# A change to a kernel

A Trainium2 kernel in raw Bass for eight cores. Each change is traced through the code before it is run; then its result is given, and at the end why.

## The inputs

From the reference program:

~~~python
kernel_name = 'mk_decoder_preln_d1_seqx_r4_e43b97'
~~~

The reference program's inputs, by name, type and shape, before any split over the cores:

~~~text
x: float32 [16, 112, 512]
ctx_2048: float32 [16, 375, 512]
mask_BxS2_ik0: int32 [16, 375]
L0_attn_Wq: float32 [512, 512]
L0_attn_Wk: float32 [512, 512]
L0_attn_Wv: float32 [512, 512]
L0_attn_Wo: float32 [512, 512]
L0_attn_Wdown: float32 [32, 32]
L0_attn_Wup: float32 [32, 32]
L0_xattn_Wq: float32 [512, 512]
L0_xattn_bq: float32 [512]
L0_xattn_Wk: float32 [512, 512]
L0_xattn_bk: float32 [512]
L0_xattn_Wv: float32 [512, 512]
L0_xattn_bv: float32 [512]
L0_xattn_Wo: float32 [512, 512]
L0_xattn_bo: float32 [512]
L0_xattn_ln_gamma: float32 [512]
L0_xattn_ln_beta: float32 [512]
L0_xattn_residual_scale: float32 []
L0_ffn_W1: float32 [2048, 512]
L0_ffn_W2: float32 [512, 2048]
L0_ffn_W3: float32 [2048, 512]
~~~

## The kernel

This version passes the check below. Parts that the changes do not touch are left out, as marked.

~~~python
import math
from contextlib import ExitStack
import concourse.bass as bass
from concourse import mybir
F32 = mybir.dt.float32
F32R = mybir.dt.float32r
I32 = mybir.dt.int32
ALU = mybir.AluOpType
ACT = mybir.ActivationFunctionType
AX_X = mybir.AxisListType.X
CORES = 8
B, T, D = 16, 112, 512
NB = B // CORES
S = 375
H, DH = 16, 32
F = 2048
P = 128
KC = D // P
HQ = P // DH
PT = NB * T
QT = HQ * T
KT = 3
KP = S // KT
SE = S + 1
EPS = 1e-5
SCALE = float(DH) ** -0.5
CLIP = 50.0
TOP, BOTTOM = math.exp(CLIP), math.exp(-CLIP)
HC = 256
CHUNKS = F // HC
FT = F // P
HSCALE = float(F) ** -0.5
W2T = 4
PIECES = FT // W2T
UNITS = NB * HQ
TILES = NB * KT
HALF = CHUNKS // 2
WORK = [(0, c, None) for c in range(HALF)] + [(None, c, t) for c in range(HALF, CHUNKS) for t in range(2)] + [(1, c, None) for c in range(HALF)]
DONE = [(0, c) for c in range(HALF)] + [(None, c) for c in range(HALF, CHUNKS)] + [(1, c) for c in range(HALF)]
TURNS = [p for p, piece in enumerate(WORK) if piece[2] is None]
LEVELS = [(2, 0, 0), (2, 0, 1), (4, 0, 0), (2, None, 2), (2, None, 3), (4, None, 1), (8, 0, 0), (2, 1, 0), (2, 1, 1), (4, 1, 0), (8, 1, 0)]
QUADS = (0, 2, 1, 3)
SLOT = {"wk": 7, "wv": 1, "ctx0": 2, "xk": 3, "ctx1": 4, "wo": 6, "xv": 5, "xo": 0, "f0": 1, "f1": 3, "f2": 6, "f3": 2, "f4": 7, "f5": 4,
        "f6": 5, "f7": 0, "g0": 7, "g1": 4, "g2": 5, "g3": 0}
SPLITS = list(SLOT)
SLOTS = 8
FREE = {"xq": (("k_ready", 2),), "xo": (("q_ready", 2),), "f0": (("v_ready", 2),), "f1": (("ck_ready", 8),), "f2": (("y1_ready", 2),),
        "f3": (("cv_ready", 3),), "f4": (("cq_ready", 2),), "f5": (("cv_ready", 6),), "f6": (("cv_ready", 6),),
        "f7": (("y2_ready", 2),), "g0": (("rows_ready", HALF + 2),), "g1": (("rows_ready", HALF + 4),),
        "g2": (("rows_ready", HALF + 6),), "g3": (("rows_ready", HALF + 8),)}
LATE_HI = {2: (("f5", 0),), 3: (("f5", 1),), 4: (("f6", 0),), 5: (("f6", 1),), 6: (("f7", 0), ("f7", 1)), 7: (("g0", 0),), 8: (("g0", 1),),
           9: (("g1", 0),), 10: (("g1", 1),), 11: (("g2", 0),), 12: (("g2", 1),), 13: (("g3", 0),), 14: (("g3", 1),)}
LATE_LO = {3: (("f5", 0), ("f5", 1)), 4: (("f6", 0),), 5: (("f6", 1),), 6: (("f7", 0), ("f7", 1)), 7: (("g0", 0),), 8: (("g0", 1),),
           9: (("g1", 0),), 10: (("g1", 1),), 11: (("g2", 0),), 12: (("g2", 1),)}
ROW_PARTS = ("wo",)
WARM = (15, 1, 3)
def split_count(name, half):
    return 2 * SPLITS.index(name) + half + 1
def level_count(width, j, n):
    return 2 * LEVELS.index((width, j, n)) + 2
def tokens(j):
    return slice(0, PT) if j is None else slice(j * T, (j + 1) * T)
def f32(ap):
    return ap.bitcast(F32)
def three_pass(pe, out, w, m, start, stop, **kind):
    pe.matmul(out, w[0], m[0], start=start, stop=False, **kind)
    pe.matmul(out, w[0], m[1], start=False, stop=False, **kind)
    return pe.matmul(out, w[1], m[0], start=False, stop=stop, **kind)
def both(pair, *index):
    return [part[index] for part in pair]
SEMS = ("zeroed padded ones_done consts_done ident_in diag_in blocks_done had_in small_in wide_in bo_in "
        "stats_done aggr_done veps_done rstd_done xn_done xt_ready x32_done wq_hi wq_lo xt_hi_done xt_lo_done "
        "folds_ready folds_done split_hi split_lo "
        "k_ready ks_done q_ready qraw_done qf_ready qs_done v_ready v_done "
        "ck_ready ck_done cv_ready cv_done "
        "sc_ready mx_done sub_done exp_done sum_done rtotal_done norm_done pt_ready pt_done av_ready oraw_done "
        "of_ready ot_hi_done ot_lo_done y1_ready x1_done "
        "cq_ready q2_done cs_ready clip_done cexp_done cav_ready "
        "rz_done on_done bo_done cot_hi cot_lo y2_ready ystats_done yaggr_done ysc_step yg_done xb_done x2_done "
        "mask_step rs_step gamma_done rows_ready rsilu_done rhf_done turned ht_done hd_ready odd_done near_step "
        "fly_step hid_hi_done hid_lo_done y3_ready out_ready out_done").split()
def build(nc, dram):
    with ExitStack() as scope:
        home = {}
        cursor = [nc.sbuf_base]
        def sb(name, shape, dt=F32):
            home[name] = -(-cursor[0] // 32) * 32
            cursor[0] = home[name] + 4 * math.prod(shape[1:])
            return nc.alloc_sbuf_tensor_at(name, shape, dt, offset=home[name])
        def over(name, first, at, shape, dt=F32):
            return nc.alloc_sbuf_tensor_at(name, shape, dt, offset=home[first] + 4 * at)
        def sem(name):
            return scope.enter_context(nc.semaphore(name))
        s = {n: sem(n) for n in SEMS}
        x_in = [sem(f"x_in_{j}") for j in range(NB)]
        arrived = {(n, h): sem(f"in_{n}_{h}") for n in SPLITS + ["xq"] for h in range(2)}
        wq_in = [sem(f"in_wq_{c}") for c in range(KC)]
        slots = [[sb(f"slot{n}_{part}", [P, KC * D], F32R) for part in ("hi", "lo")] for n in range(SLOTS)]
        raw = [over(f"raw{n}", f"slot{n}_lo", 0, [P, KC * D]) for n in range(SLOTS)]
        xq = raw[7][:].rearrange("p (c d) -> p c d", c=KC)
        x = sb("x", [T, NB, D])
        xn = sb("xn", [T, NB, D])
        xt = [sb(f"xt_{part}", [P, KC, PT], F32R) for part in ("hi", "lo")]
        ident = sb("ident", [P, P])
        had = sb("had", [P, P])
        fold_q, fold_v = sb("fold_q", [P, P]), sb("fold_v", [P, P])
        gamma, beta = sb("gamma", [T, D]), sb("beta", [T, D])
        bv = sb("bv", [KP, D])
        ones = sb("ones", [KP, T])
        eps, minus_half = sb("eps", [P, NB]), sb("minus_half", [P, NB])
        bq, bk = sb("bq", [P, KC]), sb("bk", [P, KC])
        mask, maskf, bound = sb("mask", [KP, TILES], I32), sb("maskf", [KP, TILES]), sb("bound", [KP, TILES])
        rs, rs2 = sb("rs", [P, 1]), sb("rs2", [P, 1])
        st, mv = sb("st", [T, NB, 6]), sb("mv", [T, NB, 2])
        veps, rstd = sb("veps", [T, NB]), sb("rstd", [T, NB])
        yst, ymv, ysc = sb("yst", [T, NB, 6]), sb("ymv", [T, NB, 2]), sb("ysc", [T, NB, 2])
        mx = sb("mx", [T, 2, KC])
        total, rtotal = sb("total", [T, 2, KC]), sb("rtotal", [T, 2, KC])
        blocks = sb("blocks", [DH, 2, DH])
        fence, fence_act = sb("fence", [1, 1]), sb("fence_act", [1, 1])
        stage = sb("stage", [P, 13888])
        k2 = stage[:, 0:NB * KC * SE].rearrange("p (j c s) -> p j c s", j=NB, c=KC)
        v2 = stage[0:KP, 3008:3008 + TILES * D].rearrange("p (j k d) -> p j k d", j=NB, k=KT)
        x32 = stage[:, 6080:6080 + KC * PT].rearrange("p (c n) -> p c n", c=KC)
        q2 = stage[:, 6976:6976 + KC * PT].rearrange("p (c n) -> p c n", c=KC)
        oraw = stage[:, 6976:6976 + NB * QT].rearrange("p (j n) -> p j n", j=NB)
        ks, qs, qraw = (stage[:, at:at + KC * PT].rearrange("p (c n) -> p c n", c=KC) for at in (7872, 8768, 9664))
        e = stage[0:T, 9664:9664 + 4 * QT].rearrange("t (b c q) -> t b c q", b=4, c=KC)
        e2 = stage[0:KP, 7872:7872 + 2 * HQ * QT].rearrange("p (b h n) -> p b h n", b=2, h=HQ)
        pt = stage[0:T, 11456:11456 + 2 * QT].rearrange("t (b n) -> t b n", b=2)
        down_bd, up_bd = stage[:, 11456:11456 + P], stage[:, 11456 + P:11456 + 2 * P]
        v = stage[0:T, 12352:12352 + NB * D].rearrange("t (j d) -> t j d", j=NB)
        rz = stage[:, 12352:12352 + 2 * PT].rearrange("p (b h t) -> p b h t", b=2, h=2)
        on = stage[:, 12800:12800 + 2 * PT].rearrange("p (b h t) -> p b h t", b=2, h=2)
        bo = stage[0:T, 13376:13376 + D]
        fly = [stage[:, n * FT * PT:(n + 1) * FT * PT].rearrange("p (f t) -> p f t", f=FT) for n in range(2)]
        hid = [over("hid_hi", "stage", 2 * FT * PT, [P, FT, PT], F32R), over("hid_lo", "stage", FT * PT, [P, FT, PT], F32R)]
        rows_h = stage[0:T, 10752:10752 + 2 * HC].rearrange("t (i n) -> t i n", n=HC)
        gs = stage[0:T, 11264:11264 + 2 * HC].rearrange("t (b n) -> t b n", b=2)
        gc = stage[:, 11264:11264 + 2 * HC].rearrange("p (b n) -> p b n", b=2)[:, :, 0:PT]
        ht = stage[:, 11776:11776 + 2 * PT].rearrange("p (b n) -> p b n", b=2)
        bank = [scope.enter_context(nc.psum_tensor(f"bank{n}", [P, 512], F32)) for n in range(8)]
        def out_bank(j, pair):
            return bank[4 + 2 * j + pair]
        def weight(name):
            return [part[:].rearrange("p (c d) -> p c d", c=KC) for part in slots[SLOT[name]]]
        def context(n):
            return [part[:, 0:KC * SE].rearrange("p (c s) -> p c s", c=KC) for part in slots[SLOT[f"ctx{n}"]]]
        def chunk(c):
            return [part[:].rearrange("p (two c d) -> p c two d", two=2, c=KC) for part in slots[SLOT[f"f{c}"]]]
        def halves(name, half):
            src = raw[SLOT[name]]
            if name[:3] == "ctx":
                r = slice(2 * half, 2 * half + 2)
                return [a[:, 0:KC * SE].rearrange("p (c s) -> p c s", c=KC)[:, r, 0:S] for a in [src] + slots[SLOT[name]]]
            r = slice(half * KC * D // 2, (half + 1) * KC * D // 2)
            return [a[:, r] for a in [src] + slots[SLOT[name]]]
        block = scope.enter_context(nc.Block())
        @block.sync
        def _(sp):
            def load(name, parts=range(2)):
                for sem_name, value in FREE.get(name, ()):
                    sp.wait_ge(s[sem_name], value)
                for half in parts:
                    if name in ROW_PARTS:
                        src = dram[name].rearrange("(h r) (m n) -> r h m n", h=HQ, m=KC)
                        dst = raw[SLOT[name]][:].rearrange("p (h n) -> p h n", h=HQ)
                        two = slice(2 * half, 2 * half + 2)
                        for mt in range(KC):
                            sp.dma_start(dst[DH * mt:DH * (mt + 1), two], src[:, two, mt]).then_inc(arrived[name, half], 16)
                    elif name[:3] == "ctx":
                        src = dram[name].rearrange("p (c s) -> p c s", c=KC)[:, 2 * half:2 * half + 2]
                        sp.dma_start(halves(name, half)[0], src).then_inc(arrived[name, half], 16)
                    else:
                        n = KC * D // 2
                        dst = raw[7 if name == "xq" else SLOT[name]][:, half * n:(half + 1) * n]
                        sp.dma_start(dst, dram[name][:, half * n:(half + 1) * n]).then_inc(arrived[name, half], 16)
            for j in range(NB):
# ... lines 179 to 193 left out
            load("xv")
            sp.dma_start(bv[:], dram["bv"].to_broadcast([KP, D])).then_inc(s["wide_in"], 16)
            load("xq")
            load("xo")
# ... lines 198 to 208 left out
        def _(pool):
            inverted = [0]
            def inverse_deviation(r, j):
                inverted[0] += 1
                pool.wait_ge(s["aggr_done"], NB * r + j + 1)
                pool.tensor_tensor(veps[:, j:j + 1], mv[:, j, 1:2], eps[0:T, j:j + 1], ALU.add).then_inc(s["veps_done"], 1)
                pool.wait_ge(s["veps_done"], inverted[0])
                pool.tensor_tensor(rstd[:, j:j + 1], veps[:, j:j + 1], minus_half[0:T, j:j + 1], ALU.pow).then_inc(s["rstd_done"], 1)
            def normalise(u):
                pool.wait_ge(s["rtotal_done"], u + 1)
                pool.tensor_tensor(e[:, u % 4], e[:, u % 4], rtotal[:, u % 2].unsqueeze(2).to_broadcast([T, KC, T]),
                                   ALU.mult).then_inc(s["norm_done"], 1)
            def delta_scale(j):
                pool.wait_ge(s["yaggr_done"], j + 1)
                pool.tensor_scalar(ysc[:, j, 0:1], ymv[:, j, 1:2], rs2[0:T], EPS, ALU.mult, ALU.add).then_inc(s["ysc_step"], 1)
                pool.wait_ge(s["ysc_step"], 2 * j + 1)
                pool.tensor_tensor(ysc[:, j, 1:2], ysc[:, j, 0:1], minus_half[0:T, 0:1], ALU.pow).then_inc(s["ysc_step"], 1)
            def add_beta(j):
                pool.tensor_tensor(x[:, j], x[:, j], beta[:], ALU.add).then_inc(s["xb_done"], 1)
            pool.memset(ones[:], 1.0).then_inc(s["ones_done"], 1)
            pool.memset(down_bd, 0.0).then_inc(s["zeroed"], 1)
            pool.memset(up_bd, 0.0).then_inc(s["zeroed"], 1)
            pool.memset(eps[:], EPS).then_inc(s["consts_done"], 1)
            pool.memset(minus_half[:], -0.5).then_inc(s["consts_done"], 1)
            for n in range(NB):
                for part in context(n):
                    pool.memset(f32(part[:, :, S:SE]), 0.0).then_inc(s["padded"], 1)
            pool.wait_ge(s["consts_done"], 2)
            for j in range(NB):
                inverse_deviation(0, j)
            pool.wait_ge(s["diag_in"], 32)
            pool.wait_ge(s["zeroed"], 2)
            pool.wait_ge(s["rstd_done"], NB)
            for g in range(HQ):
                r = slice(DH * g, DH * g + DH)
                for n, dst in enumerate((down_bd, up_bd)):
                    if g or n:
                        pool.wait_ge(s["blocks_done"], 2 * g + n)
                    pool.tensor_copy(dst[r, r], blocks[:, n]).then_inc(s["blocks_done"], 1)
            for u in range(UNITS):
                normalise(u)
            pool.wait_ge(s["wide_in"], 48)
            pool.wait_ge(s["rs_step"], 2)
            pool.tensor_scalar(gamma[:], gamma[:], rs[0:T], None, ALU.mult).then_inc(s["gamma_done"], 1)
            for j in range(NB):
                inverse_deviation(1, j)
            for j in range(NB):
                pool.wait_ge(s["xn_done"], NB + j + 1)
                add_beta(j)
            for j in range(NB):
                delta_scale(j)
                inverse_deviation(2, j)
        @block.tensor
        def _(pe):
            def split_ready(name, half=None):
                pe.wait_ge(s["split_lo"], split_count(name, 1 if half is None else half))
            def multiply_ones(times):
                for _ in range(times):
                    pe.matmul(bank[4][0:T, 0:T], ones[:], ones[:], start=True, stop=True)
            def transpose_x(r, j, out):
                pe.wait_ge(s["xn_done"], NB * r + j + 1)
                for c in range(KC):
                    last = pe.transpose(out[:, c * T:(c + 1) * T], xn[:, j, c * P:(c + 1) * P], ident[0:T, 0:T])
                last.then_inc(s["xt_ready"], 1)
            def project(name, out, ready, cs=range(KC)):
                w = [part[:].rearrange("p (c d) -> p c d", c=KC) for part in slots[0 if name == "wq" else SLOT[name]]]
                for c in cs:
                    if name == "wq":
                        pe.wait_ge(s["wq_lo"], c + 1)
                    elif c % 2 == 0:
                        split_ready(name, c // 2)
                    for low in range(2):
                        if name == "wq" and c == 0:
                            pe.wait_ge(s["xt_lo_done" if low else "xt_hi_done"], NB)
                        for mt in range(KC):
                            at, m = out[mt // 2][:, mt % 2 * PT:(mt % 2 + 1) * PT], slice(mt * P, (mt + 1) * P)
                            first, done = c == 0 and low == 0 and mt % 2 == 0, c == KC - 1 and low == 1
                            last = pe.matmul(at, w[0][:, c, m], xt[low][:, c], start=first, stop=done, skip_group_check=True)
                            if not low:
                                pe.matmul(at, w[1][:, c, m], xt[0][:, c], start=False, stop=False, skip_group_check=True)
                            if done and mt % 2:
                                last.then_inc(s[ready], 1)
            def cross_query(j, out):
                for half in range(2):
                    pe.wait_ge(arrived["xq", half], 16)
                for mt in range(KC):
                    for c in range(KC):
                        last = pe.matmul(out[:, mt * T:(mt + 1) * T], xq[:, c, mt * P:(mt + 1) * P], x32[:, c, j * T:(j + 1) * T],
                                         start=c == 0, stop=c == KC - 1)
                last.then_inc(s["cq_ready"], 1)
            def rows(name, j, out):
                w = weight(name)
                for c in range(KC):
                    last = three_pass(pe, out, both(xt, slice(None), c, slice(j * T, (j + 1) * T)), both(w, slice(None), c), c == 0, c == KC - 1)
                return last
            def context_keys(n, mt):
                w, ctx, out = weight("xk"), context(n), bank[4 + mt % 2]
                for c in range(KC):
                    last = three_pass(pe, out[:, 0:SE], both(w, slice(None), c, slice(mt * P, (mt + 1) * P)),
                                      both(ctx, slice(None), c), c == 0, c == KC - 1)
                last.then_inc(s["ck_ready"], 1)
            def context_values(n, kt, out):
                w, ctx = weight("xv"), context(n)
                for c in range(KC):
                    last = three_pass(pe, out[0:KP, :], both(ctx, slice(None), c, slice(kt * KP, (kt + 1) * KP)),
                                      both(w, slice(None), c), c == 0, c == KC - 1)
                last.then_inc(s["cv_ready"], 1)
            def scores(us):
                for u in us:
                    if u >= 4:
                        pe.wait_ge(s["pt_done"], u - 3)
                for mt in range(KC):
                    for u in us:
                        j, h = u // HQ, u % HQ
                        r, tokens = slice(DH * h, DH * (h + 1)), slice(j * T, (j + 1) * T)
                        last = pe.matmul(bank[h][0:T, mt * T:(mt + 1) * T], qs[r, mt, tokens], ks[r, mt, tokens], start=True, stop=True)
                        if mt == KC - 1:
                            last.then_inc(s["sc_ready"], 1)
            def transpose_p(u):
                pe.wait_ge(s["norm_done"], u + 1)
                for mt in range(KC):
                    last = pe.transpose(bank[u % HQ][0:T, mt * T:(mt + 1) * T], e[:, u % 4, mt], ident[0:T, 0:T])
                last.then_inc(s["pt_ready"], 1)
            def attend(u):
                j, h = u // HQ, u % HQ
                pe.wait_ge(s["pt_done"], u + 1)
                for mt in range(KC):
                    head = mt * HQ + h
                    last = pe.matmul(bank[6 + j][DH * mt:DH * (mt + 1), h * T:(h + 1) * T], v[:, j, head * DH:(head + 1) * DH],
                                     pt[:, u % 2, mt * T:(mt + 1) * T], start=True, stop=True)
                last.then_inc(s["av_ready"], 1)
            def fold_outputs(j):
                pe.wait_ge(s["oraw_done"], j + 1)
                pe.matmul(bank[6 + j][:, 0:QT], fold_v[:], oraw[:, j], start=True, stop=True).then_inc(s["of_ready"], 1)
            def self_output(j, out):
                split_ready("wo")
                pe.wait_ge(s["ot_lo_done"], j + 1)
                rows("wo", j, out[0:T, :]).then_inc(s["y1_ready"], 1)
            def cross_scores(n):
                j, kt = n // KT, n % KT
                for mt in range(KC):
                    for h in range(HQ):
                        if mt == 0 and n:
                            pe.wait_ge(s["cexp_done"], HQ * (n - 1) + h + 1)
                        r = slice(DH * h, DH * (h + 1))
                        last = pe.matmul(bank[h][0:KP, mt * T:(mt + 1) * T], k2[r, j, mt, kt * KP:(kt + 1) * KP],
                                         q2[r, mt, j * T:(j + 1) * T], start=True, stop=True)
                        if mt == KC - 1:
                            last.then_inc(s["cs_ready"], 1)
            def cross_attend(n):
                j, kt = n // KT, n % KT
                first, done = kt == 0, kt == KT - 1
                for h in range(HQ):
                    pe.wait_ge(s["clip_done"], HQ * n + h + 1)
                    pe.matmul(out_bank(j, 0)[DH * h:DH * (h + 1), 0:QT], ones[:, 0:DH], e2[:, n % 2, h], start=first, stop=done)
                for mt in range(KC):
                    for h in range(HQ):
                        head = mt * HQ + h
                        last = pe.matmul(out_bank(j, 1)[DH * h:DH * (h + 1), mt * T:(mt + 1) * T], v2[:, j, kt, head * DH:(head + 1) * DH],
                                         e2[:, n % 2, h, mt * T:(mt + 1) * T], start=first and mt == 0, stop=done, skip_group_check=True)
                last.then_inc(s["cav_ready"], 1)
            def cross_output(j):
                w, out = weight("xo"), out_bank(j, 0)[0:T, :]
                split_ready("xo")
                pe.wait_ge(s["bo_done"], j + 1)
                pe.matmul(out[:, QT:D], ones[0:1, :], bo[0:1, QT:D], start=False, stop=False, skip_group_check=True)
                for c in range(KC):
                    pe.wait_ge(s["cot_lo"], 2 * j + c // 2 + 1)
                    last = three_pass(pe, out, both(xt, slice(None), c, slice(j * T, (j + 1) * T)), both(w, slice(None), c),
                                      False, c == KC - 1, skip_group_check=True)
                last.then_inc(s["y2_ready"], 1)
            def up(p, kcs):
                j, c, tile = WORK[p]
                w = chunk(c)
                if p >= 4:
                    pe.wait_ge(s["rhf_done"], p - 3)
                split_ready(f"f{c}")
                for kc in kcs:
                    if tile is None:
                        last = three_pass(pe, bank[p % 4][0:T, :].rearrange("t (two d) -> t two d", two=2),
                                          both(xt, slice(None), kc, tokens(j)), both(w, slice(None), kc), kc == 0, kc == KC - 1)
                    else:
                        for two in range(2):
                            last = three_pass(pe, bank[p % 4][:, two * PT:(two + 1) * PT],
                                              both(w, slice(None), kc, two, slice(tile * P, (tile + 1) * P)), both(xt, slice(None), kc),
                                              kc == 0 and two == 0, kc == KC - 1, skip_group_check=True)
                if kcs[-1] == KC - 1:
                    last.then_inc(s["rows_ready"], 1)
            def near_read(q):
                if q >= 2:
                    pe.wait_ge(s["near_step"], 2 * (q - 1))
            def turn(p):
                q = DONE.index(WORK[p][0:2])
                pe.wait_ge(s["rhf_done"], p + 1)
                near_read(q)
                for t in range(2):
                    last = pe.transpose(bank[4 + q % 2][:, t * T:(t + 1) * T], rows_h[:, p % 2, t * P:(t + 1) * P], ident[0:T, 0:T])
                last.then_inc(s["turned"], 1)
            def hadamard(p):
                j, c, tile = WORK[p]
                q = DONE.index((j, c))
                if tile is None:
                    pe.wait_ge(s["ht_done"], TURNS.index(p) + 1)
                else:
                    pe.wait_ge(s["rhf_done"], p + 1)
                    near_read(q)
                half = 1 if tile is None else tile
                pe.matmul(bank[4 + q % 2][:, half * PT:(half + 1) * PT], had[:], ht[:, p % 2], start=True, stop=True).then_inc(s["hd_ready"], 1)
            def down(j, quad, out, parts=range(4), d=slice(0, D), alone=False):
                pe.wait_ge(s["hid_lo_done"], KC * j + QUADS.index(quad) + 1)
                for f in (4 * quad + part for part in parts):
                    group, t = f // 8, f % 8
                    name = f"g{t // 2}"
                    split_ready(name, group)
                    at = group * 2 * D + t % 2 * D
                    last = three_pass(pe, out[0:T, d], both(hid, slice(None), f, slice(j * T, (j + 1) * T)),
                                      [part[:, at + d.start:at + d.stop] for part in slots[SLOT[name]]], f == 0 or alone and f % 4 == 0, f == FT - 1,
                                      skip_group_check=True)
                if quad == QUADS[-1]:
                    last.then_inc(s["y3_ready"], 1)
# ... lines 429 to 434 left out
            project("wq", (bank[2], bank[3]), "q_ready")
            pe.wait_ge(s["blocks_done"], 2 * HQ)
            pe.matmul(bank[5][:, 0:P], down_bd, down_bd, start=True, stop=True)
            pe.matmul(bank[5][:, P:2 * P], down_bd, up_bd, start=True, stop=True).then_inc(s["folds_ready"], 1)
            project("wk", (bank[0], bank[1]), "k_ready", range(2))
            pe.wait_ge(s["folds_done"], 2)
            for half in range(2):
                pe.wait_ge(s["qraw_done"], half + 1)
                pe.matmul(bank[6 + half][:, 0:2 * PT], fold_q[:], qraw[:, 2 * half:2 * half + 2].rearrange("p c n -> p (c n)"),
                          start=True, stop=True).then_inc(s["qf_ready"], 1)
            project("wk", (bank[0], bank[1]), "k_ready", range(2, KC))
            split_ready("wv")
            rows("wv", 0, bank[4][0:T, :]).then_inc(s["v_ready"], 1)
            pe.wait_ge(s["ks_done"], 2)
            pe.wait_ge(s["qs_done"], 2)
            scores(range(HQ))
            rows("wv", 1, bank[5][0:T, :]).then_inc(s["v_ready"], 1)
            pe.wait_ge(s["padded"], 2 * NB)
# ... lines 453 to 457 left out
            for u in range(UNITS):
# ... lines 459 to 463 left out
                if u < 6:
                    pe.wait_ge(s["ck_done"], u + 1)
                    context_keys((u + 2) // KC, (u + 2) % KC)
                else:
                    pe.wait_ge(*((s["ck_done"], 8) if u == 6 else (s["x1_done"], 1)))
                    context_values(0, u - 6, bank[5 - u % 2])
                attend(u)
# ... lines 471 to 485 left out
            pe.wait_ge(s["pt_done"], UNITS)
            pe.wait_ge(s["q2_done"], 1)
            cross_scores(0)
            context_values(1, 0, bank[7])
# ... lines 490 to 501 left out
            context_values(1, 2, bank[7])
            pe.wait_ge(s["q2_done"], 2)
            cross_scores(3)
            cross_output(0)
# ... lines 506 to 509 left out
            cross_attend(4)
            transpose_x(2, 0, out_bank(0, 1))
            cross_attend(5)
            pe.wait_ge(s["cexp_done"], HQ * TILES)
            pe.wait_ge(s["xt_lo_done"], 3)
            pe.wait_ge(s["had_in"], 16)
            for p in range(len(WORK)):
# ... lines 517 to 519 left out
                if p == 2:
                    turn(1)
                    hadamard(0)
                elif p >= 2 and p - 1 in TURNS:
                    turn(p - 1)
                elif p >= 2:
                    hadamard(p - 1)
                if p == HALF - 1:
                    transpose_x(2, 1, out_bank(1, 1))
                up(p, range(2, KC))
                if p == 1:
                    cross_output(1)
                    turn(0)
                if p >= 2 and p - 1 in TURNS:
                    hadamard(p - 1)
            last = len(WORK) - 1
# ... lines 536 to 543 left out
            down(1, QUADS[-1], bank[7], d=slice(0, HC))
            down(1, QUADS[-1], bank[4], d=slice(HC, D), alone=True)
        @block.scalar
        def _(act):
            def split_hi(name, half):
                src, hi, _ = halves(name, half)
                act.wait_ge(arrived[name, half], 16 * KC if name in ROW_PARTS else 16)
                act.activation(hi, src, ACT.Copy).then_inc(s["split_hi"], 1)
            def own_x_hi(j):
                act.wait_ge(s["xt_ready"], j + 1)
                act.activation(xt[0][:, :, j * T:(j + 1) * T], bank[6 + j][:, 0:QT].rearrange("p (c t) -> p c t", c=KC),
                               ACT.Copy).then_inc(s["xt_hi_done"], 1)
            def query_weight_hi(c):
                act.wait_ge(wq_in[c], 16)
                act.activation(slots[0][0][:, c * D:(c + 1) * D], raw[0][:, c * D:(c + 1) * D], ACT.Copy).then_inc(s["wq_hi"], 1)
            def raw_queries(half):
                act.wait_ge(s["q_ready"], half + 1)
                act.activation(qraw[:, 2 * half:2 * half + 2].rearrange("p c n -> p (c n)"), bank[2 + half][:, 0:2 * PT],
                               ACT.Copy).then_inc(s["qraw_done"], 1)
            def own_keys(half):
                act.wait_ge(s["k_ready"], half + 1)
                act.activation(ks[:, 2 * half:2 * half + 2].rearrange("p c n -> p (c n)"), bank[half][:, 0:2 * PT],
                               ACT.Copy).then_inc(s["ks_done"], 1)
            def own_queries(half):
                act.wait_ge(s["qf_ready"], half + 1)
                act.activation(qs[:, 2 * half:2 * half + 2].rearrange("p c n -> p (c n)"), bank[6 + half][:, 0:2 * PT],
                               ACT.Copy).then_inc(s["qs_done"], 1)
            def own_values(j):
                act.wait_ge(s["v_ready"], j + 1)
                act.activation(v[:, j], bank[4 + j][0:T, :], ACT.Copy).then_inc(s["v_done"], 1)
            def context_keys(i):
                n, mt = i // KC, i % KC
                act.wait_ge(s["ck_ready"], i + 1)
                act.activation(k2[:, n, mt], bank[4 + mt % 2][:, 0:SE], ACT.Identity, bias=bk[:, mt:mt + 1]).then_inc(s["ck_done"], 1)
            def exp(u):
                act.wait_ge(s["sub_done"], u + 1)
                act.activation(e[:, u % 4], e[:, u % 4], ACT.Exp, scale=SCALE).then_inc(s["exp_done"], 1)
            def pt_copy(u):
                act.wait_ge(s["pt_ready"], u + 1)
                if u >= 2:
                    act.wait_ge(s["av_ready"], u - 1)
                act.activation(pt[:, u % 2], bank[u % HQ][0:T, 0:QT], ACT.Copy).then_inc(s["pt_done"], 1)
            def outputs_raw(j):
                act.wait_ge(s["av_ready"], HQ * j + HQ)
                act.activation(oraw[:, j], bank[6 + j][:, 0:QT], ACT.Copy).then_inc(s["oraw_done"], 1)
            def outputs_hi(j):
                act.wait_ge(s["of_ready"], j + 1)
                act.activation(xt[0][:, :, j * T:(j + 1) * T], bank[6 + j][:, 0:QT].rearrange("p (c t) -> p c t", c=KC),
                               ACT.Copy).then_inc(s["ot_hi_done"], 1)
            def rows_turned(j):
                act.wait_ge(s["xt_ready"], NB + j + 1)
                act.activation(x32[:, :, j * T:(j + 1) * T], bank[6][:, 0:QT].rearrange("p (c t) -> p c t", c=KC),
                               ACT.Copy).then_inc(s["x32_done"], 1)
            def cross_query(j, src):
                act.wait_ge(s["cq_ready"], j + 1)
                for mt in range(KC):
                    last = act.activation(q2[:, mt, j * T:(j + 1) * T], src[:, mt * T:(mt + 1) * T], ACT.Identity, bias=bq[:, mt:mt + 1])
                last.then_inc(s["q2_done"], 1)
            def cross_exp(n):
                if n >= 2:
                    act.wait_ge(s["cav_ready"], n - 1)
                for h in range(HQ):
                    act.wait_ge(s["cs_ready"], HQ * n + h + 1)
                    act.activation(e2[:, n % 2, h], bank[h][0:KP, 0:QT], ACT.Exp, scale=SCALE).then_inc(s["cexp_done"], 1)
            def cross_out_hi(j, p):
                act.wait_ge(s["on_done"], 2 * j + p + 1)
                act.activation(xt[0][:, 2 * p:2 * p + 2, j * T:(j + 1) * T], on[:, p], ACT.Copy).then_inc(s["cot_hi"], 1)
            def output_bias(j):
                if j == 0:
                    act.wait_ge(s["bo_in"], 16)
                act.wait_ge(s["rz_done"], 2 * j + 2)
                act.activation(out_bank(j, 0)[0:T, 0:QT], bo[:, 0:QT], ACT.Copy).then_inc(s["bo_done"], 1)
            def x_hi(j):
                act.wait_ge(s["xt_ready"], 2 * NB + j + 1)
                act.activation(xt[0][:, :, j * T:(j + 1) * T], out_bank(j, 1)[:, 0:QT].rearrange("p (c t) -> p c t", c=KC),
                               ACT.Copy).then_inc(s["xt_hi_done"], 1)
            def gate(p):
                tile = WORK[p][2]
                act.wait_ge(s["rows_ready"], p + 1)
                if p >= 2:
                    act.wait_ge(s["rhf_done"], p - 1)
                out, src = (gs[:, p % 2], bank[p % 4][0:T, 0:HC]) if tile is None else (gc[:, p % 2], bank[p % 4][:, 0:PT])
                act.activation(out, src, ACT.Silu).then_inc(s["rsilu_done"], 1)
            def turned(p):
                q = DONE.index(WORK[p][0:2])
                act.wait_ge(s["turned"], TURNS.index(p) + 1)
                if p >= 2:
                    act.wait_ge(s["hd_ready"], p - 1)
                act.activation(ht[:, p % 2], bank[4 + q % 2][:, 0:PT], ACT.Copy).then_inc(s["ht_done"], 1)
            def odd(p):
                j, c, tile = WORK[p]
                q = DONE.index((j, c))
                src = bank[4 + q % 2][:, PT + T:2 * PT] if tile is None else bank[4 + q % 2][:, PT:2 * PT]
                act.wait_ge(s["hd_ready"], p + 1)
                act.activation(fly[1][:, 2 * c + 1, tokens(j)], src, ACT.Copy).then_inc(s["odd_done"], 1)
            def hidden_hi(j, parts=range(4)):
                act.wait_ge(s["fly_step"], level_count(8, j, 0))
                for quad in (QUADS[i] for i in parts):
                    part = slice(4 * quad, 4 * quad + 4), slice(j * T, (j + 1) * T)
                    act.activation(hid[0][:, part[0], part[1]], fly[1][:, part[0], part[1]], ACT.Copy).then_inc(s["hid_hi_done"], 1)
# ... lines 644 to 646 left out
            act.wait_ge(s["ones_done"], 1)
            act.activation(fence_act[:], ones[0:1, 0:1], ACT.Exp)
            own_x_hi(0)
            query_weight_hi(0)
# ... lines 651 to 722 left out
            x_hi(0)
            act.activation(fence_act[:], ones[0:1, 0:1], ACT.Silu)
            split_hi("f4", 0)
            cross_out_hi(1, 0)
# ... lines 727 to 729 left out
            for p in range(len(WORK)):
                if p >= 2 and p - 1 in TURNS:
                    turned(p - 1)
                if p == HALF - 1:
# ... lines 734 to 736 left out
                if p == 2:
                    odd(0)
                if p >= 2 and WORK[p - 1][2] == 1:
                    odd(p - 1)
                gate(p)
                if p == 1:
                    turned(0)
                if p >= 2 and p - 1 in TURNS:
                    odd(p - 1)
                if p == 14:
# ... lines 747 to 753 left out
        def _(dve):
            def split_lo(name, half):
                src, hi, lo = halves(name, half)
                dve.wait_ge(s["split_hi"], split_count(name, half))
                dve.tensor_tensor(lo, src, f32(hi), ALU.subtract).then_inc(s["split_lo"], 1)
            def statistics(r, j):
                n = NB * r + j
                dve.bn_stats(st[:, j], x[:, j]).then_inc(s["stats_done"], 1)
                dve.wait_ge(s["stats_done"], n + 1)
                dve.memset(fence[:], 0.0)
                dve.bn_aggr(mv[:, j], st[:, j]).then_inc(s["aggr_done"], 1)
            def apply(r, j):
                dve.wait_ge(s["rstd_done"], NB * r + j + 1)
                dve.tensor_scalar(xn[:, j], x[:, j], mv[:, j, 0:1], rstd[:, j:j + 1], ALU.subtract, ALU.mult).then_inc(s["xn_done"], 1)
            def own_x_lo(j):
                dve.wait_ge(s["xt_hi_done"], j + 1)
                dve.tensor_tensor(xt[1][:, :, j * T:(j + 1) * T], bank[6 + j][:, 0:QT].rearrange("p (c t) -> p c t", c=KC),
                                  f32(xt[0][:, :, j * T:(j + 1) * T]), ALU.subtract).then_inc(s["xt_lo_done"], 1)
            def query_weight_lo(c):
                dve.wait_ge(s["wq_hi"], c + 1)
                dve.tensor_tensor(slots[0][1][:, c * D:(c + 1) * D], raw[0][:, c * D:(c + 1) * D], f32(slots[0][0][:, c * D:(c + 1) * D]),
                                  ALU.subtract).then_inc(s["wq_lo"], 1)
            def x_lo(j):
                dve.wait_ge(s["xt_hi_done"], NB + j + 1)
                dve.tensor_tensor(xt[1][:, :, j * T:(j + 1) * T], out_bank(j, 1)[:, 0:QT].rearrange("p (c t) -> p c t", c=KC),
                                  f32(xt[0][:, :, j * T:(j + 1) * T]), ALU.subtract).then_inc(s["xt_lo_done"], 1)
            def context_values(i, src):
                dve.wait_ge(s["cv_ready"], i + 1)
                dve.tensor_tensor(v2[:, i // KT, i % KT], src[0:KP, :], bv[:], ALU.add).then_inc(s["cv_done"], 1)
            def from_maximum(u):
                scores = bank[u % HQ][0:T, 0:QT].rearrange("t (c k) -> t c k", c=KC)
                dve.wait_ge(s["sc_ready"], u + 1)
                dve.reduce_max(mx[:, u % 2], scores, AX_X).then_inc(s["mx_done"], 1)
                dve.wait_ge(s["mx_done"], u + 1)
                if u >= 4:
                    dve.wait_ge(s["pt_ready"], u - 3)
                dve.tensor_tensor(e[:, u % 4], scores, mx[:, u % 2].unsqueeze(2).to_broadcast([T, KC, T]), ALU.subtract).then_inc(s["sub_done"], 1)
            def invert_total(u):
                dve.wait_ge(s["exp_done"], u + 1)
                dve.reduce_sum(total[:, u % 2], e[:, u % 4], AX_X).then_inc(s["sum_done"], 1)
                dve.wait_ge(s["sum_done"], u + 1)
                if u >= 2:
                    dve.wait_ge(s["norm_done"], u - 1)
                dve.reciprocal(rtotal[:, u % 2], total[:, u % 2]).then_inc(s["rtotal_done"], 1)
            def outputs_lo(j):
                dve.wait_ge(s["ot_hi_done"], j + 1)
                dve.tensor_tensor(xt[1][:, :, j * T:(j + 1) * T], bank[6 + j][:, 0:QT].rearrange("p (c t) -> p c t", c=KC),
                                  f32(xt[0][:, :, j * T:(j + 1) * T]), ALU.subtract).then_inc(s["ot_lo_done"], 1)
            def add_self(j, src):
                dve.wait_ge(s["y1_ready"], j + 1)
                dve.tensor_tensor(x[:, j], src[0:T, :], x[:, j], ALU.add).then_inc(s["x1_done"], 1)
                dve.wait_ge(s["x1_done"], j + 1)
            def clip(n):
                for h in range(HQ):
                    dve.wait_ge(s["cexp_done"], HQ * n + h + 1)
                    dve.tensor_scalar(e2[:, n % 2, h], e2[:, n % 2, h], bound[:, n:n + 1], BOTTOM,
                                      ALU.min, ALU.max).then_inc(s["clip_done"], 1)
            def cross_out(j, p):
                dve.wait_ge(s["cav_ready"], KT * (j + 1))
                total, values = (out_bank(j, i)[:, 2 * p * T:2 * (p + 1) * T].rearrange("p (h t) -> p h t", h=2) for i in range(2))
                dve.reciprocal(rz[:, p], total).then_inc(s["rz_done"], 1)
                dve.wait_ge(s["rz_done"], 2 * j + p + 1)
                dve.tensor_tensor(on[:, p], values, rz[:, p], ALU.mult).then_inc(s["on_done"], 1)
            def cross_out_lo(j, p):
                dve.wait_ge(s["cot_hi"], 2 * j + p + 1)
                part = slice(2 * p, 2 * p + 2), slice(j * T, (j + 1) * T)
                dve.tensor_tensor(xt[1][:, part[0], part[1]], on[:, p], f32(xt[0][:, part[0], part[1]]), ALU.subtract).then_inc(s["cot_lo"], 1)
            def delta_statistics(j):
                dve.wait_ge(s["y2_ready"], j + 1)
                dve.bn_stats(yst[:, j], out_bank(j, 0)[0:T, :]).then_inc(s["ystats_done"], 1)
                dve.wait_ge(s["ystats_done"], j + 1)
                dve.memset(fence[:], 0.0)
                dve.bn_aggr(ymv[:, j], yst[:, j]).then_inc(s["yaggr_done"], 1)
            def delta_gamma(j):
                dve.wait_ge(s["yaggr_done"], j + 1)
                dve.wait_ge(s["xt_ready"], NB + j + 1)
                dve.wait_ge(s["gamma_done"], 1)
                dve.memset(fence[:], 0.0)
                dve.scalar_tensor_tensor(out=xn[:, j], in0=out_bank(j, 0)[0:T, :], scalar=ymv[:, j, 0:1], in1=gamma[:],
                                         op0=ALU.subtract, op1=ALU.mult).then_inc(s["yg_done"], 1)
            def add_delta(j):
                dve.wait_ge(s["ysc_step"], 2 * j + 2)
                dve.wait_ge(s["yg_done"], j + 1)
                dve.wait_ge(s["xb_done"], j + 1)
                dve.memset(fence[:], 0.0)
                dve.scalar_tensor_tensor(out=x[:, j], in0=xn[:, j], scalar=ysc[:, j, 1:2], in1=x[:, j],
                                         op0=ALU.mult, op1=ALU.add).then_inc(s["x2_done"], 1)
                dve.wait_ge(s["x2_done"], j + 1)
            def hidden(p):
                tile = WORK[p][2]
                dve.wait_ge(s["rsilu_done"], p + 1)
                if tile is None:
                    if TURNS.index(p) >= 2:
                        dve.wait_ge(s["turned"], TURNS.index(p) - 1)
                    out, src, gates = rows_h[:, p % 2], bank[p % 4][0:T, HC:2 * HC], gs[:, p % 2]
                else:
                    dve.wait_ge(s["hd_ready"], p - 1)
                    out, src, gates = ht[:, p % 2], bank[p % 4][:, PT:2 * PT], gc[:, p % 2]
                dve.scalar_tensor_tensor(out=out, in0=src, scalar=HSCALE, in1=gates, op0=ALU.mult, op1=ALU.mult).then_inc(s["rhf_done"], 1)
            def near(q):
                j, c = DONE[q]
                even = bank[4 + q % 2][:, 0:PT] if j is None else bank[4 + q % 2][:, PT:PT + T]
                odd = fly[1][:, 2 * c + 1, tokens(j)]
                dve.wait_ge(s["odd_done"], q + 1)
                dve.tensor_tensor(fly[0][:, 2 * c, tokens(j)], even, odd, ALU.add).then_inc(s["near_step"], 1)
                dve.tensor_tensor(fly[0][:, 2 * c + 1, tokens(j)], even, odd, ALU.subtract).then_inc(s["near_step"], 1)
            def level(width, j, n):
                before = LEVELS.index((width, j, n))
                f = slice(2 * width * n, 2 * width * (n + 1))
                src, dst = (fly[i][:, f, tokens(j)].rearrange("p (two s) t -> p two s t", two=2) for i in ((0, 1) if width != 4 else (1, 0)))
                if width == 2:
                    dve.wait_ge(s["near_step"], 2 * DONE.index((j, 2 * n + 1)) + 2)
                if before:
                    dve.wait_ge(s["fly_step"], 2 * before)
                dve.tensor_tensor(dst[:, 0], src[:, 0], src[:, 1], ALU.add).then_inc(s["fly_step"], 1)
                dve.tensor_tensor(dst[:, 1], src[:, 0], src[:, 1], ALU.subtract).then_inc(s["fly_step"], 1)
            def flies(q):
                near(q)
                j, c = DONE[q]
                if c % 2:
                    level(2, j, c // 2)
                if c % 4 == 3 and j is not None:
                    level(4, j, c // 4)
            def hidden_lo(j, parts=range(4)):
                for i in parts:
                    quad = QUADS[i]
                    part = slice(4 * quad, 4 * quad + 4), slice(j * T, (j + 1) * T)
                    dve.wait_ge(s["hid_hi_done"], KC * j + i + 1)
                    dve.tensor_tensor(hid[1][:, part[0], part[1]], fly[1][:, part[0], part[1]], f32(hid[0][:, part[0], part[1]]),
                                      ALU.subtract).then_inc(s["hid_lo_done"], 1)
            def add_ffn(j, src, count, d):
                dve.wait_ge(s["y3_ready"], count)
                dve.tensor_tensor(x[:, j, d], src[0:T, d], x[:, j, d], ALU.add).then_inc(s["out_ready"], 1)
            for j in range(NB):
                dve.wait_ge(x_in[j], 16)
# ... lines 889 to 935 left out
            dve.wait_ge(s["mask_step"], 2)
            dve.tensor_scalar(bound[:], bound[:], BOTTOM, None, ALU.add).then_inc(s["mask_step"], 1)
            dve.tensor_scalar(rs[:], rs[:], 0.0, 0.3, ALU.max, ALU.min).then_inc(s["rs_step"], 1)
            dve.wait_ge(s["rs_step"], 1)
# ... lines 940 to 1024 left out
    def stationary(w):
        return w.T.reshape(KC, P, D).transpose(1, 0, 2).reshape(P, KC * D)
    def column(v):
        return v.reshape(KC, P).T
    def hidden(w):
        return w.T.reshape(KC, P, CHUNKS, HC).transpose(2, 1, 0, 3).reshape(CHUNKS, P, KC * HC)
# ... lines 1031 to 1049 left out
    for core in range(CORES):
# ... lines 1051 to 1056 left out
def kernel(**inputs):
    import numpy as np
    import concourse.bacc as bacc
    from concourse.bass_utils import run_bass_kernel_spmd
    nc = bacc.Bacc("TRN2", target_bir_lowering=False, num_devices=1)
    cores = layouts({n: np.asarray(a) for n, a in inputs.items()})
    dram = {n[3:]: nc.dram_tensor(n, a.shape, mybir.dt.from_np(a.dtype), kind="ExternalInput").ap() for n, a in cores[0].items()}
    dram["out"] = nc.dram_tensor("out", (NB, T, D), F32, kind="ExternalOutput").ap()
    build(nc, dram)
    r = run_bass_kernel_spmd(nc, cores, core_ids=list(range(CORES)))
    return np.concatenate([r.results[c]["out"] for c in range(CORES)], axis=0)
~~~

## The check

Each version is built for the chip and then run in the instruction-level simulator with its race detector on. The run must end, and the outputs must be finite and agree with the reference within bounds. A version can fail by a data race, a semaphore race, a deadlock, NaN or inf, wrong values, a read of memory that it has not written, or a refusal by the build. The simulator fills memory that was never written with NaN and refuses most reads of bytes that still belong to an earlier tile.

## Change 1, to the kernel above

~~~diff
--- before.py
+++ after.py
@@ -75,7 +75,7 @@
         "ck_ready ck_done cv_ready cv_done "
         "sc_ready mx_done sub_done exp_done sum_done rtotal_done norm_done pt_ready pt_done av_ready oraw_done "
         "of_ready ot_hi_done ot_lo_done y1_ready x1_done "
-        "cq_ready q2_done cs_ready clip_done cexp_done cav_ready "
+        "cq_ready q2_done cs_ready clip_done pair_done cexp_done cav_ready "
         "rz_done on_done bo_done cot_hi cot_lo y2_ready ystats_done yaggr_done ysc_step yg_done xb_done x2_done "
         "mask_step rs_step gamma_done rows_ready rsilu_done rhf_done turned ht_done hd_ready odd_done near_step "
         "fly_step hid_hi_done hid_lo_done y3_ready out_ready out_done").split()
@@ -133,6 +133,7 @@
         rz = stage[:, 12352:12352 + 2 * PT].rearrange("p (b h t) -> p b h t", b=2, h=2)
         on = stage[:, 12800:12800 + 2 * PT].rearrange("p (b h t) -> p b h t", b=2, h=2)
         bo = stage[0:T, 13376:13376 + D]
+        pair = over("pair", "slot7_hi", 0, [KP, HQ, QT])
         fly = [stage[:, n * FT * PT:(n + 1) * FT * PT].rearrange("p (f t) -> p f t", f=FT) for n in range(2)]
         hid = [over("hid_hi", "stage", 2 * FT * PT, [P, FT, PT], F32R), over("hid_lo", "stage", FT * PT, [P, FT, PT], F32R)]
         rows_h = stage[0:T, 10752:10752 + 2 * HC].rearrange("t (i n) -> t i n", n=HC)
@@ -255,6 +256,9 @@
             for j in range(NB):
                 pool.wait_ge(s["xn_done"], NB + j + 1)
                 add_beta(j)
+            for h in range(HQ):
+                pool.wait_ge(s["clip_done"], HQ + h + 1)
+                pool.tensor_tensor(pair[:, h], e2[:, 0, h], e2[:, 1, h], ALU.add).then_inc(s["pair_done"], 1)
             for j in range(NB):
                 delta_scale(j)
                 inverse_deviation(2, j)
@@ -358,14 +362,28 @@
             def cross_attend(n):
                 j, kt = n // KT, n % KT
                 first, done = kt == 0, kt == KT - 1
-                for h in range(HQ):
-                    pe.wait_ge(s["clip_done"], HQ * n + h + 1)
-                    pe.matmul(out_bank(j, 0)[DH * h:DH * (h + 1), 0:QT], ones[:, 0:DH], e2[:, n % 2, h], start=first, stop=done)
-                for mt in range(KC):
+                def heads():
+                    for mt in range(KC):
+                        for h in range(HQ):
+                            if mt == 0:
+                                pe.wait_ge(s["clip_done"], HQ * n + h + 1)
+                            head = mt * HQ + h
+                            last = pe.matmul(out_bank(j, 1)[DH * h:DH * (h + 1), mt * T:(mt + 1) * T], v2[:, j, kt, head * DH:(head + 1) * DH],
+                                             e2[:, n % 2, h, mt * T:(mt + 1) * T], start=first and mt == 0, stop=done, skip_group_check=True)
+                    return last
+                if j == 0:
+                    last = heads()
+                    if done:
+                        pe.wait_ge(s["pair_done"], HQ)
+                        for terms in (pair, e2[:, n % 2]):
+                            for h in range(HQ):
+                                last = pe.matmul(out_bank(j, 0)[DH * h:DH * (h + 1), 0:QT], ones[:, 0:DH], terms[:, h],
+                                                 start=terms is pair, stop=terms is not pair)
+                else:
                     for h in range(HQ):
-                        head = mt * HQ + h
-                        last = pe.matmul(out_bank(j, 1)[DH * h:DH * (h + 1), mt * T:(mt + 1) * T], v2[:, j, kt, head * DH:(head + 1) * DH],
-                                         e2[:, n % 2, h, mt * T:(mt + 1) * T], start=first and mt == 0, stop=done, skip_group_check=True)
+                        pe.wait_ge(s["clip_done"], HQ * n + h + 1)
+                        pe.matmul(out_bank(j, 0)[DH * h:DH * (h + 1), 0:QT], ones[:, 0:DH], e2[:, n % 2, h], start=first, stop=done)
+                    last = heads()
                 last.then_inc(s["cav_ready"], 1)
             def cross_output(j):
                 w, out = weight("xo"), out_bank(j, 0)[0:T, :]
@@ -604,6 +622,8 @@
                     act.wait_ge(s["cav_ready"], n - 1)
                 for h in range(HQ):
                     act.wait_ge(s["cs_ready"], HQ * n + h + 1)
+                    if n in (2, 3):
+                        act.wait_ge(s["pair_done"], h + 1)
                     act.activation(e2[:, n % 2, h], bank[h][0:KP, 0:QT], ACT.Exp, scale=SCALE).then_inc(s["cexp_done"], 1)
             def cross_out_hi(j, p):
                 act.wait_ge(s["on_done"], 2 * j + p + 1)
~~~

### Trace

1. Hunks in order.
 (a) `SEMS` gains `pair_done`.
 (b) `pair = over("pair", "slot7_hi", 0, [KP, HQ, QT])` is a new F32 view of slot 7's hi half.
 (c) The Pool stream gains four adds of `e2[:, 0, h]` and `e2[:, 1, h]` into `pair[:, h]`, between `add_beta` and `delta_scale`, waiting on `clip_done` and incrementing `pair_done`.
 (d) `cross_attend` is restructured. For j = 0 the ones matmuls into `out_bank(0, 0)` (bank 4) run only at kt = 2, over `pair` and then `e2[:, 0]`. For j = 1 the old order stays.
 (e) ACT's `cross_exp` gains a wait on `pair_done` for n = 2 and 3.

2. Names, shapes and space. `home["slot7_hi"]` exists, since `sb(f"slot{n}_{part}", ...)` fills it. QT is 4*112 = 448, so `pair` takes 4*448 = 1792 floats per partition, and slot 7's hi half has 2048. No SBUF is added. `pair[:, h]` is [125, 448], and so are `e2[:, 0, h]` and `e2[:, 1, h]`, all F32 in SBUF starting at partition 0. Pool touches no PSUM here. The matmul reads `ones[:, 0:DH]` [125, 32] and a moving operand of 448 columns, under 512. `terms is pair` is true for the handle and false for the AP `e2[:, n % 2]`, so start and stop come out as intended.

3. Who owns slot 7's hi half over time? `SLOT` gives it to wk, f4 and g0. `xq` is `raw[7]`, which lies over `slot7_lo`, so its load does not touch `pair`.
 - wk: its last PE read is `project("wk", ..., range(2, KC))`. The first add waits for `clip_done` 5, which follows `cexp_done` 5, which follows `cs_ready` 5 from `cross_scores(1)` on PE. That stands after the wk projection. Per the Trainium skill's tensor-engine page, matmuls start and complete in program order, so those reads are over. DVE's `split_lo` read of wk's hi half precedes the projection through `split_ready`.
 - f4: the hi half is written by `split_hi("f4", 0)`, printed after `x_hi(0)`. `x_hi(0)` waits for `xt_ready` 2*2+0+1 = 5, which is `transpose_x(2, 0)`, placed after `cross_attend(4)` on PE. `pair` is last read in `cross_attend(2)`. f4 half 1 must follow half 0, since the `split_count` values number splits in order.
 The overlay is therefore free for exactly the span used.

4. RAW on `pair`. Pool increments `pair_done` once per head, 4 in all. At n = 2, PE does `pe.wait_ge(s["pair_done"], HQ)`, value 4, before any read of it. Pool is the only incrementer, so no other increment can meet that wait.

5. RAW and WAR on `e2` against Pool.
 - Head h waits `clip_done` HQ+h+1: 5, 6, 7, 8. DVE clips n = 0 as 1..4 and n = 1 as 5..8 in FIFO order, so both inputs are clipped.
 - Overwrite of `e2[:, 0, h]` is `cross_exp(2)`, which now waits `pair_done` h+1 and already waits `cav_ready` 1.
 - Overwrite of `e2[:, 1, h]` is `cross_exp(3)`, which waits `pair_done` h+1 and `cav_ready` 2.
 - The in-place `clip(2)` follows `cexp_done` 9.., hence the adds. `cross_exp(4)` waits `cav_ready` 3, incremented by the final ones matmul over `e2[:, 0]`, and n = 5 waits 4.
 No read is left unguarded.

6. `heads()` for j = 0: does weakening the entry wait expose anything? For n = 0 it waits `clip_done` 1 before the head 0 matmul, then 2, 3, 4 at mt = 0 for the other heads. Each head's mt = 1..3 comes after its own wait. Formerly all four clips preceded the first write to bank 5. Any DVE use of bank 5 before `clip(0)` on its FIFO is finished once `clip_done` is 1, and ACT's work ahead of `cross_exp(0)` is finished once `cexp_done` is 1. Nothing relied on heads 1 to 3.

7. PSUM bits in bank 4. At n = 2 the order is pair h = 0..3 with start, then e2 h = 0..3 without. Each head writes partitions 32h..32h+31, one quadrant. The Trainium skill's PSUM page says a starting matmul clears the bank only on the quadrants it writes, so head 1's start does not clear head 0's group. The second pass accumulates, giving e(0)+e(1)+e(2), the old denominator up to rounding.
 `cross_output(0)` writes columns 448:512 with start=False and needs those bits clear. The four starting matmuls clear all of bank 4 and set only columns 0:448. That still holds, and `output_bias` writes 0:448 after `rz_done`.

8. Bank 4 is now first written by the ones matmuls later on PE than before, so every earlier wait still stands ahead of it. DVE reads it in `cross_out(0, p)` after `cav_ready` 3, and for n = 2 that increment sits on the last ones matmul, behind the heads too. Bank 5 is covered by the same increment. For j = 1, `last = heads()` keeps the old order; its inner `clip_done` waits are met already.

9. Could the new Pool position deadlock? Before the adds Pool waits `xn_done` 4, from `apply(1, 1)`, through `add_beta(1)`. ACT's `cross_exp(2)` now waits on the adds. A cycle would form if `apply(1, 1)` stood behind `clip(2)` on DVE, or if `self_output(1)` stood on PE behind something that needs `cexp_done` of n = 2.
 The exact placement is left out (PE 471 to 485 and 490 to 501, the DVE program). Printed facts that bear on it: u = 6 waits `x1_done` 1, so token row 0's self output is already done inside the loop. `context_values(1, 0, bank[7])` right after `cross_scores(0)` reuses the bank that held `fold_outputs(1)`, so `outputs_hi(1)` and `outputs_lo(1)` must precede it. `self_output(1)` needs only `ot_lo_done` 2 and wo. The f2 load waits `y1_ready` 2 ahead of f3's `cv_ready` 3 on the same SP stream, which fits an early `self_output(1)`. `cross_scores(3)` needs `q2_done` 2, a bound after n = 2 but consistent with early placement.
 The printed code shows no cycle, though the DVE order cannot be read.

10. The other direction: adds wait `clip(1)`, which waits `cross_exp(1)`, which waits no `pair_done`; `cross_scores(1)` waits `cexp_done` of n = 0. Behind the adds, `delta_scale(0)` waits `yaggr_done` 1, which needs `cross_output(0)`, after `cross_attend(2)`. That attend needs `pair_done` 4 but nothing later from Pool. No cycle there.

11. Pool neighbours. The Trainium skill's GPSIMD page warns that consecutive Pool instructions do not order different cores. The adds read only what DVE wrote and write disjoint heads of `pair`; the preceding `add_beta` writes `x`. No dependence crosses cores.

12. Weighing. Memory ordering, bits, shapes and operands all close. The riskiest new access is the `pair` overlay on slot 7's hi half, closed at its start by `pool.wait_ge(s["clip_done"], HQ + h + 1)` and at its end by `x_hi(0)` waiting `xt_ready` 5 ahead of `split_hi("f4", 0)`. The residual risk is a deadlock through `xn_done` 4 if the unseen DVE order puts `apply(1, 1)` late. The forecast is a pass.

Verdict before the run: it passes the check (chance of passing: 86 in 100).

### Result

The version passed the check.

## Why change 1 passed

A near version failed with a data race:

~~~text
RaceCondition: Single-core race (core 0)
READ(stage_107) without proper synchronization with prior op WRITE(stage_107) which is Pool instruction #42, but this READ is only synchronized with Pool instructions through #39.
Prior Instruction I-278 :  PL TensorTensor wait:S[clip_done]>=5 out=[dt.float32@stage_107_set+9664:[[13888, 125], [1, 448]]] in=[dt.float32@stage_107_set+7872:[[13888, 125], [1, 448]], dt.float32@stage_107_set+9664:[[13888, 125], [1, 448]]] op=AluOpType.add  update:S[pair_done]++1
[cut]
~~~

From that version to this one:

~~~diff
--- before.py
+++ after.py
@@ -128,5 +128,4 @@
         e = stage[0:T, 9664:9664 + 4 * QT].rearrange("t (b c q) -> t b c q", b=4, c=KC)
         e2 = stage[0:KP, 7872:7872 + 2 * HQ * QT].rearrange("p (b h n) -> p b h n", b=2, h=HQ)
-        pair = stage[0:KP, 9664:9664 + HQ * QT].rearrange("p (h n) -> p h n", h=HQ)
         pt = stage[0:T, 11456:11456 + 2 * QT].rearrange("t (b n) -> t b n", b=2)
         down_bd, up_bd = stage[:, 11456:11456 + P], stage[:, 11456 + P:11456 + 2 * P]
@@ -135,4 +134,5 @@
         on = stage[:, 12800:12800 + 2 * PT].rearrange("p (b h t) -> p b h t", b=2, h=2)
         bo = stage[0:T, 13376:13376 + D]
+        pair = over("pair", "slot7_hi", 0, [KP, HQ, QT])
         fly = [stage[:, n * FT * PT:(n + 1) * FT * PT].rearrange("p (f t) -> p f t", f=FT) for n in range(2)]
         hid = [over("hid_hi", "stage", 2 * FT * PT, [P, FT, PT], F32R), over("hid_lo", "stage", FT * PT, [P, FT, PT], F32R)]
~~~

The likeliest break was where the pair sums are stored. In the near version `pair` began at stage 9664. `e2` begins at 7872 and each of its two buffers holds 4*448 = 1792 floats, so 9664 is exactly `e2[:, 1]`. The message shows this: instruction I-278, Pool #42, has its output and second input both at 9664, waiting `clip_done` 5. That add overwrote `e2[:, 1, 0]` in place. The racing READ's instruction is cut. It is likely a value matmul of `cross_attend(1)`, which reads `e2[:, 1, h]` after waiting only for the same `clip_done` count, with no `pair_done` wait between.

The passing version moves `pair` by `over("pair", "slot7_hi", 0, [KP, HQ, QT])`, so Pool and PE both only read `e2`. Pool's reads are protected from the next overwrite by `act.wait_ge(s["pair_done"], h + 1)`, and PE's reads of `pair` by `pe.wait_ge(s["pair_done"], HQ)`. The slot is free in that span: wk's PE reads precede `cross_scores(1)`, and f4's hi half is written after `x_hi(0)`.

The deciding rule, that a read must be synchronised with an earlier write of its bytes, comes from the message. The addresses come from the code. A pass here says nothing about the chip, which was not run.

The trace in hindsight. The forecast was right. Step 3 decided it, by showing slot 7's hi half free from wk's last read to f4's first write; step 5 closed the `e2` overwrites.

Step 9 is false where it says "u = 6 waits `x1_done` 1": the line gives u = 6 `ck_done` 8, and u = 7 waits `x1_done` 1. Its use, that row 0's self output is done inside the loop, survives.

Step 9's placement of `apply(1, 1)`, step 3's order of the f4 halves and step 6's work ahead of `cross_exp(0)` rested on left-out lines. The pass settles the deadlock doubt of steps 9 and 12 for the simulator.

To carry over. When a change sums two buffers on one engine while another engine still reads them, work out the sum's address against both buffers, then check the borrowed slot's last reader before and first writer after.
